# A change to a kernel

A Trainium2 kernel in Tile for eight cores. Each change is traced through the code before it is run; then its result is given, and at the end why.

## The inputs

From the reference program:

~~~python
kernel_name = 'mk_macaron_d1_jaxref_r4_e87e2b'
~~~

The reference program's inputs, by name, type and shape, before any split over the cores:

~~~text
L0_attn_x: bfloat16 [16, 512, 256]
L0_attn_Wq: bfloat16 [256, 1024]
L0_attn_bq: bfloat16 [1024]
L0_attn_Wkv: bfloat16 [256, 2048]
L0_attn_bkv: bfloat16 [2048]
L0_attn_Wo: bfloat16 [1024, 256]
L0_attn_bo: bfloat16 [256]
L0_ffn_slot_query: bfloat16 [1, 16, 256]
L0_ffn_d_Wq: bfloat16 [256, 256]
L0_ffn_d_Wk: bfloat16 [256, 256]
L0_ffn_d_Wv: bfloat16 [256, 256]
L0_ffn_d_Wo: bfloat16 [256, 256]
L0_ffn_d_bq: bfloat16 [256]
L0_ffn_d_bk: bfloat16 [256]
L0_ffn_d_bv: bfloat16 [256]
L0_ffn_d_bo: bfloat16 [256]
L0_ffn_c_Wq: bfloat16 [256, 256]
L0_ffn_c_Wk: bfloat16 [256, 256]
L0_ffn_c_Wv: bfloat16 [256, 256]
L0_ffn_c_Wo: bfloat16 [256, 256]
L0_ffn_c_bq: bfloat16 [256]
L0_ffn_c_bk: bfloat16 [256]
L0_ffn_c_bv: bfloat16 [256]
L0_ffn_c_bo: bfloat16 [256]
L0_ffn_e_ln_g: bfloat16 [16, 256]
L0_ffn_e_ln_b: bfloat16 [16, 256]
L0_ffn_e_W1: bfloat16 [16, 256, 1024]
L0_ffn_e_b1: bfloat16 [16, 1024]
L0_ffn_e_Wg: bfloat16 [16, 256, 1024]
L0_ffn_e_bg: bfloat16 [16, 1024]
L0_ffn_e_W2: bfloat16 [16, 1024, 256]
L0_ffn_e_b2: bfloat16 [16, 256]
~~~

## The kernel

This version passes the check below.

~~~python
import contextlib
import numpy as np
import ml_dtypes
import concourse.bass as bass
from concourse import mybir
from concourse.replica_groups import get_cc_xor_peer_info
F32 = mybir.dt.float32
BF16 = mybir.dt.bfloat16
F16 = mybir.dt.float16
ACT = mybir.ActivationFunctionType
ALU = mybir.AluOpType
AX = mybir.AxisListType
GROUPS = [list(range(8))]
EXP_SET = "natural_log_exp_and_others"
ALL8 = ("core_a", "core_b", "hbm")
def input_shard_spec():
    spec = {"L0_attn_x": (ALL8, None, None)}
    for n, nd in (("ln_g", 2), ("ln_b", 2), ("W1", 3), ("b1", 2), ("Wg", 3), ("bg", 2), ("W2", 3), ("b2", 2)):
        spec["L0_ffn_e_" + n] = (ALL8,) + (None,) * (nd - 1)
    return spec
C_ID, C_NEG, C_BDM, C_SEL, C_FIRST = np.cumsum([0, 128, 128, 8, 16]).tolist()
C_BS, C_OBD, C_EX, C_CAUS, C_COS, C_SIN, C_END = np.cumsum([C_FIRST, 512, 128, 1024, 128, 512, 512]).tolist()
def _consts():
    p = np.arange(128)
    c = np.zeros((128, C_END), np.float32)
    c[:, C_ID:C_NEG] = np.eye(128)
    c[:, C_NEG:C_BDM] = -np.eye(128)
    c[:, C_BDM:C_SEL] = (p[:, None] // 16) == np.arange(8)[None, :]
    c[:, C_SEL:C_FIRST] = (p[:, None] % 16) == np.arange(16)[None, :]
    c[:, C_BS:C_OBD] = p[:, None] == np.arange(512)[None, :] // 16
    c[:, C_OBD:C_EX] = (p[:, None] // 16) == (p[None, :] // 16)
    c[:, C_CAUS:C_COS] = p[:, None] <= p[None, :]
    ang = (10000.0 ** (-2.0 * (p % 32) / 64.0))[:, None] * np.arange(512)[None, :]
    c[:, C_COS:C_SIN] = np.cos(ang)
    c[:, C_SIN:C_END] = np.where((p % 64) < 32, -1.0, 1.0)[:, None] * np.sin(ang)
    ex = c[:, C_EX:C_CAUS].reshape(128, 4, 2, 8, 16)
    for t in range(4):
        for i in range(2):
            for h in range(8):
                ex[t * 16 + 8 * i + h, t, i, h, :] = -1.0
    return c.astype(ml_dtypes.bfloat16)
class Bank:
    def __init__(self, tc):
        self.tc, self.first = tc, None
    def mm(self, out, lhsT, rhs, stop=False):
        nc = self.tc.nc
        i = nc.tensor.matmul(out, lhsT=lhsT, rhs=rhs, start=self.first is None, stop=stop, skip_group_check=True)
        if self.first is None:
            self.first = i
        else:
            self.tc.add_manual_dep(
                i.ins, self.first.ins.name,
                mybir.DependencyInfo(mybir.DependencyClass.NoSync, mybir.DependencyReason.DATA),
                reason="bank clear first",
            )
        return i
def kernel(tc, ins, outs):
    nc = tc.nc
    out = outs[0]
    I = {k[3:]: v.ap() if hasattr(v, "ap") and callable(v.ap) else v for k, v in ins.items()}
    consts_d = nc.inline_tensor(_consts(), name="consts")
    with tc.sbuf_pool(name="w", bufs=1) as W, tc.sbuf_pool(name="a", bufs=1) as A, \
            tc.sbuf_pool(name="tl", bufs=2) as TL, tc.sbuf_pool(name="t", bufs=1) as T, \
            tc.psum_pool(name="ps", bufs=2) as PS, contextlib.ExitStack() as stack:
        def big():
            return PS.tile([128, 2, 512], F32, name="s", bufs=2)
        def otile():
            return PS.tile([128, 2, 512], F32, name="o", bufs=1)
        def gt(shape, dt=F32):
            return PS.tile(shape, dt, name="g", bufs=2)
        def bank():
            return Bank(tc)
        nc.scalar.preload_act_table_set(EXP_SET)
        x0 = A.tile([128, 8, 256], BF16, name="x0")
        xd = I["attn_x"].rearrange("b (t p) d -> p (b t) d", p=128)
        cst = W.tile([128, C_END], BF16, name="cst")
        def load2(name, cols, eng):
            t = W.tile([128, 2, cols], BF16, name="w_" + name)
            eng.dma_start(out=t[:], in_=I[name].rearrange("(k p) n -> p k n", p=128))
            return t
        R_DQ, R_DV, R_DBO, R_N1 = 0, 2, 4, 6
        R_G, R_B, R_B2, R_CQ, R_CK, R_CV, R_BQ, R_BK, R_BV, R_N = (6 + np.cumsum([0, 4, 4, 4, 2, 2, 2, 8, 8, 8])).tolist()
        stg1 = A.tile([R_N1, 128], BF16, name="stg1")
        stg = A.tile([R_N - R_N1, 128], BF16, name="stg")
        cols = lambda nm: I[nm].rearrange("(r c) -> r c", c=128)
        ecols = lambda nm: I[nm].rearrange("e (r c) -> (e r) c", c=128)
        SY = nc.sync
        SY.dma_start(out=x0[:, 0:4, :], in_=xd[:, 0:4, :])
        SY.dma_start(out=cst[:, 0:C_FIRST], in_=consts_d[:, 0:C_FIRST])
        dWk = load2("ffn_d_Wk", 256, SY)
        slot = A.tile([16, 256], BF16, name="slot")
        SY.dma_start(out=slot[:], in_=I["ffn_slot_query"].rearrange("o s d -> (o s) d"))
        SY.dma_start(out=stg1[R_DQ:R_DQ + 2, :], in_=cols("ffn_d_bq"))
        dWq = load2("ffn_d_Wq", 256, SY)
        SY.dma_start(out=stg1[R_DV:R_DV + 2, :], in_=cols("ffn_d_bv"))
        SY.dma_start(out=stg1[R_DBO:R_DBO + 2, :], in_=cols("ffn_d_bo"))
        SY.dma_start(out=x0[:, 4:8, :], in_=xd[:, 4:8, :])
        dWv = load2("ffn_d_Wv", 256, SY)
        dWo = load2("ffn_d_Wo", 256, SY)
        for r0, n, src in ((R_G, 4, ecols("ffn_e_ln_g")), (R_B, 4, ecols("ffn_e_ln_b")), (R_B2, 4, ecols("ffn_e_b2")),
                           (R_CQ, 2, cols("ffn_c_bq")), (R_CK, 2, cols("ffn_c_bk")), (R_CV, 2, cols("ffn_c_bv")),
                           (R_BQ, 8, cols("attn_bq")), (R_BK, 16, cols("attn_bkv"))):
            SY.dma_start(out=stg[r0 - R_N1:r0 - R_N1 + n, :], in_=src)
        cWq = load2("ffn_c_Wq", 256, SY)
        eb = W.tile([32, 128], BF16, name="eb")
        SY.dma_start(out=eb[0:16, :], in_=ecols("ffn_e_b1"))
        SY.dma_start(out=eb[16:32, :], in_=ecols("ffn_e_bg"))
        SY.dma_start(out=cst[:, C_BS:C_OBD], in_=consts_d[:, C_BS:C_OBD])
        eW1 = W.tile([128, 2, 2, 1024], BF16, name="eW1")
        eWg = W.tile([128, 2, 2, 1024], BF16, name="eWg")
        eW2 = W.tile([128, 2, 8, 256], BF16, name="eW2")
        SY.dma_start(out=eW1[:], in_=I["ffn_e_W1"].rearrange("e (k p) f -> p e k f", p=128))
        SY.dma_start(out=eWg[:], in_=I["ffn_e_Wg"].rearrange("e (k p) f -> p e k f", p=128))
        cbo = A.tile([128, 256], BF16, name="cbo")
        SY.dma_start(out=cbo[:], in_=I["ffn_c_bo"].partition_broadcast(128))
        SY.dma_start(out=eW2[:], in_=I["ffn_e_W2"].rearrange("e (k p) f -> p e k f", p=128))
        cWk = load2("ffn_c_Wk", 256, SY)
        cWv = load2("ffn_c_Wv", 256, SY)
        cWo = load2("ffn_c_Wo", 256, SY)
        SY.dma_start(out=cst[:, C_OBD:], in_=consts_d[:, C_OBD:])
        wkv = I["attn_Wkv"].rearrange("(k p) n -> p k n", p=128)
        wqk = W.tile([128, 2, 2, 1024], BF16, name="wqk")
        SY.dma_start(out=wqk[:, 0], in_=I["attn_Wq"].rearrange("(k p) n -> p k n", p=128))
        SY.dma_start(out=wqk[:, 1], in_=wkv[:, :, 0:1024])
        aWv = W.tile([128, 2, 1024], BF16, name="aWv")
        SY.dma_start(out=aWv[:], in_=wkv[:, :, 1024:2048])
        aWo = W.tile([128, 8, 256], BF16, name="aWo")
        SY.dma_start(out=aWo[:], in_=I["attn_Wo"].rearrange("(k p) n -> p k n", p=128))
        abo = A.tile([128, 256], BF16, name="abo")
        SY.dma_start(out=abo[:], in_=I["attn_bo"].partition_broadcast(128))
        ident = cst[:, C_ID:C_NEG]
        negI = cst[:, C_NEG:C_BDM]
        bdm = cst[:, C_BDM:C_SEL]
        sel = cst[:, C_SEL:C_FIRST]
        bsel = cst[0:32, C_BS:C_OBD]
        onesBD = cst[:, C_OBD:C_EX]
        expd = cst[:, C_EX:C_CAUS].rearrange("p (t i c) -> p t i c", t=4, i=2)
        causal = cst[:, C_CAUS:C_COS]
        cosT = cst[:, C_COS:C_SIN]
        sinT = cst[:, C_SIN:C_END]
        ident16 = W.tile([128, 128], F16, name="ident16")
        ident32 = W.tile([128, 128], F32, name="ident32")
        sel32 = W.tile([128, 16], F32, name="sel32")
        nc.gpsimd.tensor_copy(out=ident32[:], in_=ident)
        nc.gpsimd.tensor_copy(out=sel32[:], in_=sel)
        nc.gpsimd.tensor_copy(out=ident16[:], in_=ident)
        epst = W.tile([128, 1], F32, name="epst")
        nc.vector.memset(epst[:], 1e-5)
        mean32 = W.tile([128, 128], F32, name="mean32")
        nc.vector.memset(mean32[:], 1.0 / 256.0)
        def split(pool, name, src, hp, eng=None, **kw):
            hi = pool.tile(list(src.shape), F16, name=name + "h", **kw)
            (eng or nc.vector.tensor_copy)(out=hi[:], in_=src)
            if not hp:
                return [hi]
            lo = pool.tile(list(src.shape), F16, name=name + "l", **kw)
            nc.vector.tensor_tensor(out=lo[:], in0=src, in1=hi[:], op=ALU.subtract)
            return [hi, lo]
        def terms(a, b):
            return [(x, y) for i, x in enumerate(a) for j, y in enumerate(b) if i + j < 2]
        def rstd_of(var_ap, n, name):
            ln = TL.tile([128, n], F32, name="ln" + name)
            p = var_ap.shape[0]
            nc.scalar.activation(out=ln[0:p], in_=var_ap, func=ACT.Ln, bias=epst[0:p, :])
            rs = TL.tile([128, n], F32, name="rs" + name)
            nc.scalar.activation(out=rs[0:p], in_=ln[0:p], func=ACT.Exp, scale=-0.5)
            return rs
        def layernorm_T(x, b, xnT, hp, pool=TL):
            st = TL.tile([128, 4, 6], F32, name="st")
            mv = TL.tile([128, 4, 2], F32, name="mv")
            for t in range(4):
                nc.vector.bn_stats(out=st[:, t, :], in_=x[:, 4 * b + t, :])
            for t in range(4):
                nc.vector.bn_aggr(out=mv[:, t, :], in_=st[:, t, :])
            rs = rstd_of(mv[:, :, 1], 4, "a")
            nb = TL.tile([128, 4], F32, name="nb")
            nc.vector.scalar_tensor_tensor(out=nb[:], in0=mv[:, :, 0], scalar=-1.0, in1=rs[:], op0=ALU.mult, op1=ALU.mult)
            dt = F32 if hp else xnT[0].dtype
            xn = pool.tile([128, 4, 256], dt, name="xn%d" % hp)
            for t in range(4):
                if t % 2 == 0:
                    nc.scalar.activation(out=xn[:, t, :], in_=x[:, 4 * b + t, :], func=ACT.Identity,
                                         bias=nb[:, t:t + 1], scale=rs[:, t:t + 1])
                else:
                    nc.vector.tensor_scalar(out=xn[:, t, :], in0=x[:, 4 * b + t, :], scalar1=rs[:, t:t + 1],
                                            scalar2=nb[:, t:t + 1], op0=ALU.mult, op1=ALU.add)
            idt = {F32: ident32, F16: ident16}.get(dt)
            idt = ident if idt is None else idt[:]
            bs = slice(b * 512, (b + 1) * 512)
            if hp:
                for k in range(2):
                    tp = gt([128, 512], F32)
                    for t in range(4):
                        nc.tensor.transpose(tp[:, t * 128:(t + 1) * 128], xn[:, t, k * 128:(k + 1) * 128], idt)
                    nc.scalar.copy(out=xnT[0][:, k, bs], in_=tp[:])
                    nc.vector.tensor_tensor(out=xnT[1][:, k, bs], in0=tp[:], in1=xnT[0][:, k, bs], op=ALU.subtract)
            else:
                tp = gt([128, 2, 512], dt)
                for t in range(4):
                    for k in range(2):
                        nc.tensor.transpose(tp[:, k, t * 128:(t + 1) * 128], xn[:, t, k * 128:(k + 1) * 128], idt)
                nc.vector.tensor_copy(out=xnT[0][:, 0, bs], in_=tp[:, 0, :])
                nc.scalar.copy(out=xnT[0][:, 1, bs], in_=tp[:, 1, :])
        def exchange(dst, src):
            with tc.collective(replica_groups=GROUPS, shared_outs=[dst[:]], sems=1) as cc:
                (recv,) = cc.sems
                inc = cc.remote_dma_broadcast_einops(dst[:], src[:], remote_sem=recv, rearrange="R p S f -> S p R f")
                cc.wait_inc(recv, inc, acquire=[dst[:]])
        B2 = range(2)
        bsl = [slice(b * 512, (b + 1) * 512) for b in B2]
        def first_attention(x, b, xnT, attn32, hp, pool, VdL):
            np_ = 2 if hp else 1
            dAp = dA[:np_]
            mx = T.tile([128, 2], F16, name="mx", bufs=2)
            PT = [(T, pool)[n].tile([128, 4, 256], F16, name="PT%d" % n, bufs=2) for n in range(np_)]
            U = T.tile([128, 2, 128], F32, name="U", bufs=2)
            def norm():
                layernorm_T(x, b, xnT, hp, pool)
            def peak():
                for i in range(2):
                    sp = gt([128, 512])
                    for k in range(2):
                        nc.tensor.matmul(sp[:], lhsT=dA[0][:, k, i * 128:(i + 1) * 128], rhs=xnT[0][:, k, bsl[b]],
                                         start=k == 0, stop=k == 1)
                    nc.vector.tensor_reduce(out=mx[:, i:i + 1], in_=sp[:], axis=AX.X, op=ALU.max)
            def values():
                for t2 in range(2):
                    vp = gt([128, 512])
                    bk = bank()
                    for tt in range(2):
                        t = t2 * 2 + tt
                        for k in range(2):
                            for n, xp_ in enumerate(xnT):
                                bk.mm(vp[:, tt * 256:(tt + 1) * 256], xp_[:, k, b * 512 + t * 128:b * 512 + (t + 1) * 128],
                                      dWv[:, k, :], stop=k == 1 and n == np_ - 1)
                    vv = vp[:].rearrange("p (t i c) -> p t i c", t=2, i=2)
                    nc.scalar.copy(out=Vd[:, b, 2 * t2:2 * t2 + 2, :, 0:128], in_=vv)
                    if hp:
                        nc.vector.tensor_tensor(out=VdL[:, b, 2 * t2:2 * t2 + 2], in0=vv,
                                                in1=Vd[:, b, 2 * t2:2 * t2 + 2, :, 0:128], op=ALU.subtract)
            def weigh():
                sb_ = big()
                for t2 in range(2):
                    bk = bank()
                    for tt in range(2):
                        t = t2 * 2 + tt
                        o_ = sb_[:, t2, tt * 256:(tt + 1) * 256]
                        for k in range(2):
                            for xp_, ap_ in terms(xnT, dAp):
                                bk.mm(o_, xp_[:, k, b * 512 + t * 128:b * 512 + (t + 1) * 128], ap_[:, k, :])
                        for i in range(2):
                            bk.mm(o_[:, i * 128:(i + 1) * 128], mx[:, i:i + 1].broadcast_to([128, 128]), negI, stop=i == 1)
                    src = sb_[:, t2, :].rearrange("p (t c) -> p t c", t=2)
                    ts_ = slice(2 * t2, 2 * t2 + 2)
                    if hp:
                        P32 = pool.tile([128, 2, 256], F32, name="P32", bufs=2)
                        nc.scalar.activation(out=P32[:], in_=src, func=ACT.Exp)
                        nc.gpsimd.tensor_copy(out=PT[0][:, ts_], in_=P32[:])
                        nc.vector.tensor_tensor(out=PT[1][:, ts_], in0=P32[:], in1=PT[0][:, ts_], op=ALU.subtract)
                    else:
                        nc.scalar.activation(out=PT[0][:, ts_], in_=src, func=ACT.Exp)
            def mix():
                op = gt([128, 2, 129])
                rr = T.tile([128, 2], F32, name="rr", bufs=2)
                bk = bank()
                for i in range(2):
                    for t in range(4):
                        for n in range(np_):
                            bk.mm(op[:, i, 0:129], PT[n][:, t, i * 128:(i + 1) * 128], Vd[:, b, t, i, :],
                                  stop=t == 3 and n == np_ - 1)
                            if hp and n == 0:
                                bk.mm(op[:, i, 0:128], PT[0][:, t, i * 128:(i + 1) * 128], VdL[:, b, t, i, :])
                nc.vector.reciprocal(out=rr[:], in_=op[:, :, 128])
                for i in range(2):
                    nc.vector.scalar_tensor_tensor(
                        out=U[:, i, :].rearrange("p (h d) -> p h d", h=8),
                        in0=op[:, i, 0:128].rearrange("p (h d) -> p h d", h=8), scalar=rr[:, i:i + 1],
                        in1=bdm.unsqueeze(2).broadcast_to([128, 8, 16]), op0=ALU.mult, op1=ALU.mult)
            def gather_heads():
                ap_ = gt([128, 2, 16])
                for i in range(2):
                    nc.tensor.matmul(ap_[:, i, :], lhsT=U[:, i, :], rhs=sel32[:], start=True, stop=True)
                for i in range(2):
                    nc.vector.tensor_scalar(out=attn32[:, i, :, b], in0=ap_[:, i, :], scalar1=bias[:, R_DV + i:R_DV + i + 1],
                                            scalar2=None, op0=ALU.add)
            return norm, peak, values, weigh, mix, gather_heads
        def send_slots(attn32, hp):
            np_ = 2 if hp else 1
            att = attn32[:].rearrange("p i s b -> p i (s b)")
            attnT = split(T, "attnT", att, True) if hp else [att]
            ops = gt([128, 2, 32])
            bk = bank()
            for k in range(2):
                for i in range(2):
                    for n in range(np_):
                        bk.mm(ops[:, k, :], dWo[:, i, k * 128:(k + 1) * 128], attnT[n][:, i, :], stop=i == 1 and n == np_ - 1)
            o_s = T.tile([128, 8, 8], F32, name="o_s")
            nc.vector.tensor_tensor(out=o_s[:].rearrange("p r (k x) -> p k r x", k=2),
                                    in0=ops[:].rearrange("p k (r x) -> p k r x", x=4),
                                    in1=dcT[:].rearrange("p r k e b -> p k r (e b)"), op=ALU.add)
            o_r = A.tile([128, 8, 8], F32, name="o_r")
            exchange(o_r, o_s)
            return o_r
        def experts(o_r, hp):
            np_ = 2 if hp else 1
            orv = o_r[:].rearrange("p r (k x) -> p r k x", k=2)
            flat = lambda t: t[:].rearrange("p r k e b -> p (r k e b)")
            zp = gt([128, 2, 2, 8, 16])
            bk = bank()
            bk.mm(zp[:].rearrange("p w e f c -> p (w e f c)"), eb[:], bsel)
            sq = T.tile([128, 8, 8], F32, name="sq")
            sqv = sq[:].rearrange("p r (k x) -> p r k x", k=2)
            nc.vector.tensor_tensor(out=sq[:], in0=o_r[:], in1=o_r[:], op=ALU.mult)
            stp = gt([128, 2, 32])
            bks = bank()
            for n, v in enumerate((orv, sqv)):
                for k in range(2):
                    bks.mm(stp[:, n, :].rearrange("p (r x) -> p r x", x=4), mean32[:], v[:, :, k, :], stop=k == 1)
            m2 = T.tile([128, 32], F32, name="m2")
            var = T.tile([128, 32], F32, name="var")
            lnv = T.tile([128, 32], F32, name="lnv")
            rs = T.tile([128, 32], F32, name="rsx")
            cg = T.tile([128, 8, 8], F32, name="cg")
            h32 = T.tile([128, 8, 8], F32, name="h32")
            u = T.tile([128, 2, 256], F32, name="u", bufs=1)
            with tc.manual_schedule(engines={mybir.EngineType.Activation}):
                nc.scalar.activation(out=m2[:], in_=stp[:, 0, :], func=ACT.Square)
                nc.vector.tensor_tensor(out=var[:], in0=stp[:, 1, :], in1=m2[:], op=ALU.subtract)
                nc.scalar.activation(out=lnv[:], in_=var[:], func=ACT.Ln, bias=epst[:])
                nc.scalar.activation(out=rs[:], in_=lnv[:], func=ACT.Exp, scale=-0.5)
                nc.scalar.preload_act_table_set("silu_and_others")
                spread = lambda a: a.rearrange("p (r x) -> p r x", x=4).unsqueeze(2).broadcast_to([128, 8, 2, 4])
                cgv = cg[:].rearrange("p r (k x) -> p r k x", k=2)
                nc.vector.tensor_tensor(out=cgv, in0=orv, in1=spread(stp[:, 0, :]), op=ALU.subtract)
                cgf = cg[:].rearrange("p r y -> p (r y)")
                nc.vector.tensor_tensor(out=cgf, in0=cgf, in1=flat(rep_["g"]), op=ALU.mult)
                nc.vector.tensor_tensor(out=cgv, in0=cgv, in1=spread(rs[:]), op=ALU.mult)
                hT = [T.tile([128, 8, 2, 2, 2], F16, name="hT%d" % n) for n in range(np_)]
                if hp:
                    hf = h32[:].rearrange("p r y -> p (r y)")
                    nc.vector.tensor_tensor(out=hf, in0=cgf, in1=flat(rep_["b"]), op=ALU.add)
                    nc.vector.tensor_copy(out=flat(hT[0]), in_=hf)
                    nc.vector.tensor_tensor(out=flat(hT[1]), in0=hf, in1=flat(hT[0]), op=ALU.subtract)
                else:
                    nc.vector.tensor_tensor(out=flat(hT[0]), in0=cgf, in1=flat(rep_["b"]), op=ALU.add)
                obT = T.tile([128, 8, 8], F32, name="obT")
                nc.gpsimd.tensor_tensor(out=obT[:].rearrange("p r y -> p (r y)"), in0=o_r[:].rearrange("p r y -> p (r y)"),
                                        in1=flat(rep_["b2"]), op=ALU.add)
                for w, Wt in enumerate((eW1, eWg)):
                    for e in range(2):
                        for f in range(8):
                            for k in range(2):
                                for n in range(np_):
                                    bk.mm(zp[:, w, e, f, :].rearrange("p (r b) -> p r b", b=2), Wt[:, e, k, f * 128:(f + 1) * 128],
                                          hT[n][:, :, k, e, :], stop=k == 1 and n == np_ - 1)
                nc.scalar.activation(out=u[:], in_=zp[:].rearrange("p w e f b -> p w (e f b)"), func=ACT.Silu)
                nc.scalar.preload_act_table_set(EXP_SET)
            ug32 = T.tile([128, 256], F32, name="ug32", bufs=1) if hp else None
            ug = [T.tile([128, 2, 8, 16], F16, name="ug%d" % n) for n in range(np_)]
            uf = lambda t: t[:].rearrange("p e f c -> p (e f c)")
            if hp:
                nc.vector.tensor_tensor(out=ug32[:], in0=u[:, 0, :], in1=u[:, 1, :], op=ALU.mult)
                nc.vector.tensor_copy(out=uf(ug[0]), in_=ug32[:])
                nc.vector.tensor_tensor(out=uf(ug[1]), in0=ug32[:], in1=uf(ug[0]), op=ALU.subtract)
            else:
                nc.vector.tensor_tensor(out=uf(ug[0]), in0=u[:, 0, :], in1=u[:, 1, :], op=ALU.mult)
            yp = gt([128, 2, 2, 16])
            bk = bank()
            for e in range(2):
                for n in range(np_):
                    for f in range(8):
                        for k in range(2):
                            bk.mm(yp[:, k, e, :], eW2[:, e, f, k * 128:(k + 1) * 128], ug[n][:, e, f, :],
                                  stop=f == 7 and n == np_ - 1)
            y_s = T.tile([128, 8, 8], F32, name="y_s")
            nc.vector.tensor_tensor(out=y_s[:].rearrange("p r (m b) -> p m r b", b=2),
                                    in0=yp[:].rearrange("p k e (r b) -> p (k e) r b", b=2),
                                    in1=obT[:].rearrange("p r (m b) -> p m r b", b=2), op=ALU.add)
            y_r = A.tile([128, 8, 8], F32, name="y_r")
            exchange(y_r, y_s)
            return y_r
        def project_q(xnT, hp):
            np_ = 2 if hp else 1
            qT = [A.tile([128, 2, 1024], F16, name="qT%d" % n) for n in range(np_)]
            for b in B2:
                for i in range(2):
                    qp = gt([128, 512])
                    for k in range(2):
                        for n in range(np_):
                            nc.tensor.matmul(qp[:], lhsT=cWq[:, k, i * 128:(i + 1) * 128], rhs=xnT[n][:, k, bsl[b]],
                                             start=k == 0 and n == 0, stop=k == 1 and n == np_ - 1)
                    bq = bias[:, R_CQ + i:R_CQ + i + 1]
                    nc.scalar.activation(out=qT[0][:, i, bsl[b]], in_=qp[:], func=ACT.Identity, bias=bq)
                    if hp:
                        nc.vector.scalar_tensor_tensor(out=qT[1][:, i, bsl[b]], in0=qp[:], scalar=bq, in1=qT[0][:, i, bsl[b]],
                                                       op0=ALU.add, op1=ALU.subtract)
            return qT
        def second_attention(y_r, qT, xres, x_out, hp, between=None):
            np_ = 2 if hp else 1
            yv = y_r[:].rearrange("p r (k x) -> p k r x", k=2)
            oT = [T.tile([128, 2, 32], F16, name="oT%d" % n) for n in range(np_)]
            ov_ = [t[:].rearrange("p k (r x) -> p k r x", x=4) for t in oT]
            nc.vector.tensor_copy(out=ov_[0], in_=yv)
            if hp:
                nc.vector.tensor_tensor(out=ov_[1], in0=yv, in1=ov_[0], op=ALU.subtract)
            kvp = gt([128, 2, 2, 32])
            bk = bank()
            for w, Wt in enumerate((cWk, cWv)):
                for i in range(2):
                    for k in range(2):
                        for n in range(np_):
                            bk.mm(kvp[:, w, i, :], Wt[:, k, i * 128:(i + 1) * 128], oT[n][:, k, :], stop=k == 1 and n == np_ - 1)
            k32 = T.tile([128, 2, 2, 16], F32 if hp else F16, name="k32")
            v16 = T.tile([128, 2, 2, 16], F16, name="v16")
            for w, r0, sc, dst in ((0, R_CK, 0.25, k32), (1, R_CV, 1.0, v16)):
                for i in range(2):
                    nc.vector.tensor_scalar(out=dst[:, i].rearrange("p b s -> p s b"),
                                            in0=kvp[:, w, i, :].rearrange("p (s b) -> p s b", b=2),
                                            scalar1=bias[:, r0 + i:r0 + i + 1], scalar2=sc, op0=ALU.add, op1=ALU.mult)
            kk = split(T, "kk", k32[:].rearrange("p i b s -> p (i b s)"), True) if hp else \
                [k32[:].rearrange("p i b s -> p (i b s)")]
            def blocks(eng, nm, src):
                t = T.tile([128, 2, 2, 128], F16, name=nm)
                eng.tensor_tensor(out=t[:].rearrange("p i b (h s) -> p (i b) h s", h=8),
                                  in0=src.rearrange("p (m s) -> p m s", s=16).unsqueeze(2).broadcast_to([128, 4, 8, 16]),
                                  in1=bdm.unsqueeze(1).unsqueeze(3).broadcast_to([128, 4, 8, 16]), op=ALU.mult)
                return t
            BDk = [blocks(nc.vector, "BDk%d" % n, kk[n][:] if hp else kk[n]) for n in range(np_)]
            BDv = blocks(nc.gpsimd, "BDv", v16[:].rearrange("p i b s -> p (i b s)"))
            VO = T.tile([128, 2, 2, 256], F16, name="VO")
            tl = {}
            def row_max(b):
                s1 = big()
                s1v = s1[:].rearrange("p a (t c) -> p (a t) c", t=2)
                for t in range(4):
                    for i in range(2):
                        nc.tensor.matmul(s1v[:, t, i * 128:(i + 1) * 128],
                                         lhsT=qT[0][:, i, b * 512 + t * 128:b * 512 + (t + 1) * 128], rhs=BDk[0][:, i, b, :],
                                         start=True, stop=True)
                    if t % 2 == 1:
                        a = t // 2
                        nc.vector.tensor_reduce(out=mx2[:, b, 32 * a:32 * a + 32],
                                                in_=s1[:, a].rearrange("p (n s) -> p n s", s=16), axis=AX.X, op=ALU.max)
            def max_T(b):
                mp = gt([128, 128], F16)
                nc.tensor.transpose(mp[:], mx2[:, b, :], ident16[:])
                mT = tl["mT", b] = T.tile([128, 128], F16, name="mT", bufs=2)
                nc.vector.tensor_copy(out=mT[:], in_=mp[:])
            def probs(b):
                P = tl["P", b] = T.tile([128, 2, 512], F16, name="PTc", bufs=2)
                s2 = big()
                for i in range(2):
                    bk = bank()
                    for bd_, q_ in terms(BDk, qT):
                        bk.mm(s2[:, i, :], bd_[:, i, b, :], q_[:, i, bsl[b]])
                    for t in range(4):
                        bk.mm(s2[:, i, t * 128:(t + 1) * 128], expd[:, t, i, :], tl["mT", b][:], stop=t == 3)
                    nc.scalar.activation(out=P[:, i, :], in_=s2[:, i, :], func=ACT.Exp)
            def v_out(b):
                vop = gt([128, 2, 256])
                for i in range(2):
                    nc.tensor.matmul(vop[:, i, :], lhsT=BDv[:, i, b, :], rhs=cWo[:, i, :], start=True, stop=True)
                nc.vector.tensor_scalar(out=VO[:, b], in0=vop[:], scalar1=0.5, scalar2=None, op0=ALU.mult)
            def normalise(b):
                P = tl["P", b]
                lp = big()
                for i in range(2):
                    nc.tensor.matmul(lp[:, i, :], lhsT=onesBD, rhs=P[:, i, :], start=True, stop=True)
                    lnl = T.tile([128, 512], F32, name="lnl", bufs=2)
                    nc.scalar.activation(out=lnl[:], in_=lp[:, i, :], func=ACT.Ln)
                    rl = T.tile([128, 512], F16, name="rl", bufs=2)
                    nc.scalar.activation(out=rl[:], in_=lnl[:], func=ACT.Exp, scale=-1.0)
                    nc.vector.tensor_tensor(out=P[:, i], in0=P[:, i], in1=rl[:], op=ALU.mult)
            def finish(b):
                xp = otile()
                for t2 in range(2):
                    bk = bank()
                    for i in range(2):
                        for tt in range(2):
                            t = 2 * t2 + tt
                            bk.mm(xp[:, t2, tt * 256:(tt + 1) * 256], tl["P", b][:, i, t * 128:(t + 1) * 128], VO[:, b, i, :],
                                  stop=i == 1)
                    sl = slice(4 * b + 2 * t2, 4 * b + 2 * t2 + 2)
                    nc.vector.tensor_tensor(out=x_out[:, sl, :], in0=xp[:, t2, :].rearrange("p (t d) -> p t d", t=2),
                                            in1=xres[:, sl, :], op=ALU.add)
            for b in B2:
                row_max(b)
                max_T(b)
            for b in B2:
                probs(b)
                v_out(b)
                normalise(b)
                finish(b)
                if b == 0 and between:
                    between()
        def addrow(name, x, row):
            r = A.tile([128, 8, 256], F32, name=name)
            for b in range(2):
                nc.gpsimd.tensor_tensor(out=r[:, 4 * b:4 * b + 4, :], in0=x[:, 4 * b:4 * b + 4, :],
                                        in1=row[:].unsqueeze(1).broadcast_to([128, 4, 256]), op=ALU.add)
            return r
        with tc.sbuf_pool(name="hp", bufs=1, reuse_waits="tile") as HP:
            sps = gt([128, 2, 16], BF16)
            for k in range(2):
                nc.tensor.transpose(sps[:, k, :], slot[:, k * 128:(k + 1) * 128], ident[0:16, 0:16])
            slotT = HP.tile([128, 2, 16], BF16, name="slotT")
            nc.vector.tensor_copy(out=slotT[:], in_=sps[:])
            wps = gt([128, 2, 256], BF16)
            for k in range(2):
                for i in range(2):
                    nc.tensor.transpose(wps[:, i, k * 128:(k + 1) * 128], dWk[:, k, i * 128:(i + 1) * 128], ident)
            dWkT = HP.tile([128, 2, 256], BF16, name="dWkT")
            nc.vector.tensor_copy(out=dWkT[:], in_=wps[:])
            bias = W.tile([128, R_N], F32, name="bias")
            bps = gt([128, R_N1], BF16)
            nc.tensor.transpose(bps[:], stg1[:], ident[0:R_N1, 0:R_N1])
            nc.vector.tensor_copy(out=bias[:, 0:R_N1], in_=bps[:])
            qps = gt([128, 2, 16])
            bk = bank()
            for i in range(2):
                for k in range(2):
                    bk.mm(qps[:, i, :], dWq[:, k, i * 128:(i + 1) * 128], slotT[:, k, :], stop=k == 1)
            qT16 = HP.tile([128, 2, 16], F32, name="qT16")
            for i in range(2):
                nc.vector.tensor_scalar(out=qT16[:, i, :], in0=qps[:, i, :], scalar1=bias[:, R_DQ + i:R_DQ + i + 1],
                                        scalar2=0.25, op0=ALU.add, op1=ALU.mult)
            BDq = HP.tile([128, 2, 128], F32, name="BDq")
            for i in range(2):
                nc.vector.tensor_tensor(
                    out=BDq[:, i, :].rearrange("p (h s) -> p h s", h=8),
                    in0=qT16[:, i, :].unsqueeze(1).broadcast_to([128, 8, 16]),
                    in1=bdm.unsqueeze(2).broadcast_to([128, 8, 16]), op=ALU.mult)
            BDq2 = split(HP, "BDq", BDq[:], True)
            aps = gt([128, 2, 256])
            bk = bank()
            for k in range(2):
                for i in range(2):
                    for n, part in enumerate(BDq2):
                        bk.mm(aps[:, k, i * 128:(i + 1) * 128], dWkT[:, i, k * 128:(k + 1) * 128], part[:, i, :], stop=n == 1)
            dA = split(W, "dA", aps[:], True)
            Vd = W.tile([128, 2, 4, 2, 129], F16, name="Vd")
            VdL = HP.tile([128, 2, 4, 2, 128], F16, name="VdL")
            nc.gpsimd.memset(Vd[:, :, :, :, 128:129].rearrange("p b t i o -> p (b t i o)"), 1.0)
            dcT = W.tile([128, 8, 2, 2, 2], F32, name="dcT")
            for k in range(2):
                nc.gpsimd.tensor_scalar(
                    out=dcT[:, :, k], in0=slotT[:, k, :].rearrange("p (r e) -> p r e", e=2).unsqueeze(3).broadcast_to([128, 8, 2, 2]),
                    scalar1=bias[:, R_DBO + k:R_DBO + k + 1], scalar2=None, op0=ALU.add)
            bps = gt([128, R_N - R_N1], BF16)
            nc.tensor.transpose(bps[:], stg[:], ident[0:R_N - R_N1, 0:R_N - R_N1])
            nc.vector.tensor_copy(out=bias[:, R_N1:R_N], in_=bps[:])
            rep_ = {}
            for nm, r0 in (("g", R_G), ("b", R_B), ("b2", R_B2)):
                rep_[nm] = W.tile([128, 8, 2, 2, 2], F32, name="rep" + nm)
                for k in range(2):
                    nc.gpsimd.tensor_copy(out=rep_[nm][:, :, k],
                                          in_=bias[:, r0 + k:r0 + 4:2].unsqueeze(1).unsqueeze(3).broadcast_to([128, 8, 2, 2]))
            mx2 = W.tile([128, 2, 128], F16, name="mx2")
            nc.gpsimd.memset(mx2[:], 0.0)
            nc.vector.tensor_scalar(out=cbo[:], in0=cbo[:], scalar1=0.5, scalar2=None, op0=ALU.mult)
            x0r = addrow("xr", x0, cbo)
            x1 = A.tile([128, 8, 256], F32, name="x1")
            xnT = [(A, HP)[n].tile([128, 2, 1024], F16, name="xnT%d" % n) for n in range(2)]
            attn32 = T.tile([128, 2, 16, 2], F32, name="attn32")
            steps = [first_attention(x0, b, xnT, attn32, True, HP, VdL) for b in B2]
            for f in zip(*steps):
                for g in f:
                    g()
            o_r = send_slots(attn32, True)
            y_r = experts(o_r, True)
            qT = project_q(xnT, True)
        x2 = A.tile([128, 8, 256], F32, name="x1")
        xn1T = A.tile([128, 2, 1024], BF16, name="xn1T")
        Rall = A.tile([128, 2, 8, 2, 4], F32, name="Rall")
        xn2T = [A.tile([128, 2, 1024], F16, name="xnT0")]
        attn16 = T.tile([128, 2, 16, 2], F16, name="attn16")
        OFF = [0, 512, 896, 1152, 1280]
        def qk_project(b, c, w, qk):
            pp = gt([128, 512])
            for k in range(2):
                nc.tensor.matmul(pp[:], lhsT=wqk[:, w, k, bass.ds(128 * c, 128)],
                                 rhs=xn1T[:, k, bass.ds(b * 512, 512)], start=k == 0, stop=k == 1)
            nc.scalar.activation(out=qk[:, w, :], in_=pp[:], func=ACT.Identity, bias=bias[:, bass.ds((R_BQ, R_BK)[w] + c, 1)])
        def swap_halves(qs, qk):
            for h in range(4):
                g = h ^ 1
                nc.sync.dma_start(out=qs[32 * h:32 * h + 32], in_=qk[32 * g:32 * g + 32])
        def rotate(qr, qk, qs):
            nc.vector.tensor_tensor(out=qk[:], in0=qk[:], in1=cosT.unsqueeze(1).broadcast_to([128, 2, 512]), op=ALU.mult)
            nc.vector.tensor_tensor(out=qs[:], in0=qs[:], in1=sinT.unsqueeze(1).broadcast_to([128, 2, 512]), op=ALU.mult)
            nc.vector.tensor_tensor(out=qr[:], in0=qk[:], in1=qs[:], op=ALU.add)
        def v_project(Va, b, t, hf):
            vp = gt([128, 512])
            for k in range(2):
                nc.tensor.matmul(vp[:], lhsT=xn1T[:, k, b * 512 + t * 128:b * 512 + (t + 1) * 128],
                                 rhs=aWv[:, k, 512 * hf:512 * hf + 512], start=k == 0, stop=k == 1)
            nc.vector.tensor_copy(out=Va[:, b, t, 8 * hf:8 * hf + 8, 0:64], in_=vp[:].rearrange("p (h d) -> p h d", h=8))
        def to_OT(dst, c, Os):
            tp = gt([128, 512], BF16)
            for i in range(4):
                nc.tensor.transpose(tp[:, i * 128:(i + 1) * 128], Os[:, i].rearrange("p h d -> p (h d)"), ident)
            nc.vector.tensor_scalar(out=dst, in0=tp[:], scalar1=bias[:, bass.ds(R_BV + c, 1)], scalar2=None, op0=ALU.add)
        def out_begin(OT, cs):
            xp = big()
            bks = [bank(), bank()]
            out_more(OT, cs, xp, bks)
            return xp, bks
        def out_more(OT, cs, xp, bks):
            for t in range(4):
                for c in cs:
                    bks[t // 2].mm(xp[:, t // 2, (t % 2) * 256:(t % 2) * 256 + 256], OT[:, c, t * 128:(t + 1) * 128], aWo[:, c, :],
                                   stop=c == 7)
        def out_end(b, xp):
            for t2 in range(2):
                sl = bass.ds(4 * b + 2 * t2, 2)
                nc.vector.tensor_tensor(out=x2[:, sl, :], in0=xp[:, t2, :].rearrange("p (t d) -> p t d", t=2),
                                        in1=x1r[:, sl, :], op=ALU.add)
        d2 = [first_attention(x2, b, xn2T, attn16, False, TL, None) for b in B2]
        with tc.sbuf_pool(name="ta", bufs=2, reuse_waits="tile") as TA:
            Va = TA.tile([128, 2, 4, 16, 65], BF16, name="Va", bufs=1)
            nc.gpsimd.memset(Va[:, :, :, :, 64:65].rearrange("p b t i o -> p (b t i o)"), 1.0)
            OTs = [TA.tile([128, 8, 512], BF16, name="OT") for _ in range(2)]
            U_ = [(b, c) for b in range(2) for c in range(8)]
            st = {}
            def proj(u, w):
                if u < 16:
                    if w == 0:
                        st["qk", u] = TA.tile([128, 2, 512], BF16, name="qk", bufs=4)
                    qk_project(*U_[u], w, st["qk", u])
                    if w == 1:
                        st["qs", u] = TA.tile([128, 2, 512], BF16, name="qs", bufs=3)
                        swap_halves(st["qs", u], st["qk", u])
            def rot(u):
                if u < 16:
                    st["qr", u] = TA.tile([128, 2, 512], BF16, name="qr", bufs=3)
                    rotate(st["qr", u], st.pop(("qk", u)), st.pop(("qs", u)))
            def scores(u, js):
                if u >= 16:
                    return
                if js[0] == 0:
                    st["P", u] = TA.tile([128, 2, 1280], BF16, name="P")
                P, qr = st["P", u], st["qr", u]
                sp = big()
                o = 0
                for j in js:
                    n = 512 - 128 * j
                    for hh in range(2):
                        nc.tensor.matmul(sp[:, hh, o:o + n], lhsT=qr[64 * hh:64 * hh + 64, 1, j * 128:(j + 1) * 128],
                                         rhs=qr[64 * hh:64 * hh + 64, 0, j * 128:512], start=True, stop=True)
                    o += n
                nc.scalar.activation(out=P[:, :, OFF[js[0]]:OFF[js[-1] + 1]], in_=sp[:, :, 0:o], func=ACT.Exp, scale=0.125)
            def mask(u, j):
                if u < 16:
                    step = OFF[j + 1] - OFF[j]
                    v = st["P", u][:, :, OFF[j]:OFF[j] + 2 * step].rearrange("p h (a c) -> p h a c", a=2)[:, :, :, 0:128] \
                        if OFF[j] + 2 * step <= 1280 else None
                    if v is None:
                        for jj in (j, j + 1):
                            v = st["P", u][:, :, OFF[jj]:OFF[jj] + 128]
                            nc.gpsimd.tensor_tensor(out=v, in0=v, in1=causal.unsqueeze(1).broadcast_to([128, 2, 128]), op=ALU.mult)
                    else:
                        nc.gpsimd.tensor_tensor(out=v, in0=v, in1=causal.unsqueeze(1).unsqueeze(1).broadcast_to([128, 2, 2, 128]),
                                                op=ALU.mult)
            def pv(u, i0, i1):
                if not 0 <= u < 16:
                    return
                b, c = U_[u]
                if i0 == 0:
                    st["o", u] = otile()
                    st["bk", u] = [bank(), bank()]
                op, P = st["o", u], st["P", u]
                for i in range(i0, i1):
                    for hh in range(2):
                        for j in range(i + 1):
                            st["bk", u][hh].mm(op[:, hh, 65 * i:65 * i + 65], P[:, hh, OFF[j] + (i - j) * 128:OFF[j] + (i - j + 1) * 128],
                                               Va[:, b, j, 2 * c + hh, :], stop=j == i)
                if i1 == 4:
                    ov = op[:, :, 0:260].rearrange("p h (i c) -> p h i c", c=65)
                    nc.vector.reciprocal(out=Rall[:, b, c], in_=ov[:, :, :, 64])
                    Os = st["Os", u] = TA.tile([128, 4, 2, 64], BF16, name="Os")
                    nc.vector.tensor_tensor(out=Os[:].rearrange("p i h d -> p h i d"), in0=ov[:, :, :, 0:64],
                                            in1=Rall[:, b, c].unsqueeze(3).broadcast_to([128, 2, 4, 64]), op=ALU.mult)
            def tr(u):
                if 0 <= u < 16:
                    b, c = U_[u]
                    to_OT(OTs[b][:, c, :], c, st.pop(("Os", u)))
                    if u == 7:
                        xp, _ = out_begin(OTs[0], range(8))
                        out_end(0, xp)
                    if u == 14:
                        st["xp"] = out_begin(OTs[1], range(7))
                    if u == 15:
                        out_more(OTs[1], (7,), *st["xp"])
                        out_end(1, st["xp"][0])
            vs = [(0, t, 0) for t in range(4)] + [(0, t, 1) for t in range(4)] + [(1, t, hf) for hf in range(2) for t in range(4)]
            def vstep(k=1):
                for _ in range(k):
                    if vs:
                        v_project(Va, *vs.pop(0))
            second_attention(y_r, qT, x0r, x1, True, lambda: layernorm_T(x1, 0, [xn1T], False))
            for u in range(3):
                proj(u, 0)
                proj(u, 1)
            vstep(4)
            rot(0)
            rot(1)
            layernorm_T(x1, 1, [xn1T], False)
            x1r = addrow("xr", x1, abo)
            def step(n):
                scores(n, (0,))
                proj(n + 3, 0)
                rot(n + 2)
                scores(n, (1,))
                mask(n, 0)
                pv(n - 1, 0, 2)
                proj(n + 3, 1)
                scores(n, (2, 3))
                mask(n, 2)
                pv(n - 1, 2, 4)
                tr(n - 2)
                vstep(2 if n < 2 else 1)
                if 0 <= n - 10 < len(d2[0]):
                    d2[0][n - 10]()
            with tc.manual_schedule(engines={mybir.EngineType.PE}):
                for n in range(18):
                    step(n)
        TG = stack.enter_context(tc.sbuf_pool(name="tg", bufs=1, reuse_waits="tile"))
        every = TG.tile([128, 8, 2048], BF16, name="every")
        for b in range(2):
            nc.gpsimd.memset(every[:, :, 1024 * b:1024 * b + 1024], 0.0)
        for f in d2[1]:
            f()
        R_ = Rall[:].rearrange("p b c h i -> p (b c h i)")
        hi_ok = TL.tile([128, 128], F32, name="hi_ok", bufs=1)
        nc.vector.tensor_scalar(out=hi_ok[:], in0=R_, scalar1=1e25, scalar2=None, op0=ALU.is_le)
        ok = TL.tile([128, 128], F32, name="ok", bufs=1)
        nc.vector.scalar_tensor_tensor(out=ok[:], in0=R_, scalar=1e-25, in1=hi_ok[:], op0=ALU.is_ge, op1=ALU.mult)
        okc = TL.tile([128, 2], F32, name="okc", bufs=1)
        nc.vector.tensor_reduce(out=okc[:, 0:1], in_=ok[:], axis=AX.X, op=ALU.min)
        nc.vector.memset(okc[:, 1:2], 1.0)
        okp = gt([128, 1])
        nc.tensor.matmul(okp[0:1, :], lhsT=okc[:, 0:1], rhs=okc[:, 1:2], start=True, stop=True)
        oki = TL.tile([1, 1], mybir.dt.int32, name="oki", bufs=1)
        nc.vector.tensor_copy(out=oki[:], in_=okp[0:1, :])
        n_ok = nc.values_load(oki[0:1, 0:1], min_val=0, max_val=128)
        with tc.If(n_ok < 128, preferred_fallthrough_block=False):
            with tc.sbuf_pool(name="tb", bufs=1) as TB:
                negm = TB.tile([128, 4, 512], F32, name="negm")
                nc.gpsimd.memset(negm[:], 0.0)
                for i in range(4):
                    nc.gpsimd.affine_select(out=negm[:, i, :], in_=negm[:, i, :], pattern=[[-1, 512]], compare_op=ALU.is_ge,
                                            fill=-3.0e38, base=128 * i, channel_multiplier=1)
                Vb = TB.tile([128, 4, 128], BF16, name="Vb")
                OT = TB.tile([128, 8, 512], BF16, name="OTb")
                qk = TB.tile([128, 2, 512], BF16, name="qkb")
                qs = TB.tile([128, 2, 512], BF16, name="qsb")
                qr = TB.tile([128, 2, 512], BF16, name="qrb")
                Os = TB.tile([128, 4, 2, 64], BF16, name="Osb")
                with tc.For_i(0, 2, 1) as b:
                    with tc.For_i(0, 8, 1) as c:
                        vp = gt([128, 512])
                        for t in range(4):
                            for k in range(2):
                                nc.tensor.matmul(vp[:, t * 128:(t + 1) * 128], lhsT=xn1T[:, k, bass.ds(b * 512 + t * 128, 128)],
                                                 rhs=aWv[:, k, bass.ds(128 * c, 128)], start=k == 0, stop=k == 1)
                        nc.vector.tensor_copy(out=Vb[:].rearrange("p t d -> p (t d)"), in_=vp[:])
                        for w in range(2):
                            qk_project(b, c, w, qk)
                        swap_halves(qs, qk)
                        rotate(qr, qk, qs)
                        for i in range(4):
                            for hh in range(2):
                                hs = slice(64 * hh, 64 * hh + 64)
                                sp = gt([128, 512])
                                nc.tensor.matmul(sp[:], lhsT=qr[hs, 0, i * 128:(i + 1) * 128], rhs=qr[hs, 1, :], start=True, stop=True)
                                sm = TB.tile([128, 512], F32, name="sm")
                                nc.vector.tensor_tensor(out=sm[:], in0=sp[:], in1=negm[:, i, :], op=ALU.add)
                                nm = TB.tile([128, 1], F32, name="nm")
                                nc.vector.tensor_reduce(out=nm[:], in_=sm[:], axis=AX.X, op=ALU.max)
                                nc.vector.tensor_scalar(out=sm[:], in0=sm[:], scalar1=nm[:], scalar2=None, op0=ALU.subtract)
                                pe = TB.tile([128, 512], F32, name="pe")
                                ls = TB.tile([128, 1], F32, name="ls")
                                nc.scalar.activation(out=pe[:], in_=sm[:], func=ACT.Exp, scale=0.125, accum_out=ls[:])
                                lr = TB.tile([128, 1], F32, name="lr")
                                nc.vector.reciprocal(out=lr[:], in_=ls[:])
                                pn = TB.tile([128, 512], BF16, name="pn")
                                nc.vector.tensor_scalar(out=pn[:], in0=pe[:], scalar1=lr[:], scalar2=None, op0=ALU.mult)
                                tp = gt([128, 512], BF16)
                                for j in range(i + 1):
                                    nc.tensor.transpose(tp[:, j * 128:(j + 1) * 128], pn[:, j * 128:(j + 1) * 128], ident)
                                pt = TB.tile([128, 512], BF16, name="pt")
                                nc.vector.tensor_copy(out=pt[:, 0:128 * (i + 1)], in_=tp[:, 0:128 * (i + 1)])
                                op = gt([128, 64])
                                for j in range(i + 1):
                                    nc.tensor.matmul(op[:], lhsT=pt[:, j * 128:(j + 1) * 128], rhs=Vb[:, j, 64 * hh:64 * hh + 64],
                                                     start=j == 0, stop=j == i)
                                nc.vector.tensor_copy(out=Os[:, i, hh, :], in_=op[:])
                        to_OT(OT[:, bass.ds(c, 1), :].rearrange("p o t -> p (o t)"), c, Os)
                    xp, _ = out_begin(OT, range(8))
                    out_end(b, xp)
                for b in B2:
                    for f in first_attention(x2, b, xn2T, attn16, False, TL, None):
                        f()
        o_r = send_slots(attn16, False)
        x2r = addrow("xr", x2, cbo)
        x3 = A.tile([128, 8, 256], BF16, name="x0")
        y_r = experts(o_r, False)
        qT = project_q(xn2T, False)
        second_attention(y_r, qT, x2r, x3, False)
        pieces = ((0, 2), (2, 4), (4, 6), (6, 8))
        with tc.collective(replica_groups=GROUPS, shared_outs=[every[:]], sems=len(pieces)) as cc:
            for (t0, t1), sem in zip(pieces, cc.sems):
                dst = every[:, :, t0 * 256:t1 * 256]
                for arm in tc.SwitchCoreId([mybir.EngineType.Pool], n=128):
                    me = arm.logical % 8
                    if me == 0:
                        if t0 == 0:
                            cc.wait_entry_barrier(synchronizes=[every[:]])
                        total = sum(bin(get_cc_xor_peer_info(arm.logical + r, r).peer_dma_mask).count("1") for r in range(1, 8))
                        cc.wait_inc(sem, total, acquire=[dst])
                    else:
                        to = get_cc_xor_peer_info(arm.logical, me)
                        cc.remote_dma(dst[:, me, :], x3[:, t0:t1, :].rearrange("p t d -> p (t d)"), remote_sem=sem,
                                      pid=to.peer_pid, routing_id=to.peer_routing_id, dma_engine_mask=to.peer_dma_mask)
        od = out.rearrange("(r b) (t p) d -> r p (b t) d", r=8, p=128)
        ev = every[:].rearrange("p r (t d) -> p r t d", d=256)
        for t0, t1 in pieces:
            nc.sync.dma_start(out=od[0, :, t0:t1], in_=x3[:, t0:t1, :])
            for t in range(t0, t1):
                nc.sync.dma_start(out=od[1:8, :, t].rearrange("r p d -> p r d"), in_=ev[:, 1:8, t])
~~~

## The check

Each version is built for the chip and then run in the instruction-level simulator with its race detector on. The run must end, and the outputs must be finite and agree with the reference within bounds. A version can fail by a data race, a semaphore race, a deadlock, NaN or inf, wrong values, a read of memory that it has not written, or a refusal by the build. The simulator fills memory that was never written with NaN and refuses most reads of bytes that still belong to an earlier tile. Tile gives a tile its slot at its first write; tiles of one tag take their slots in the order in which the code first writes them, while other ready work may be reordered; a deadlock over slots is found when the kernel is built.

## Change 1, to the kernel above

~~~diff
--- before.py
+++ after.py
@@ -726,8 +726,6 @@
                     step(n)
         TG = stack.enter_context(tc.sbuf_pool(name="tg", bufs=1, reuse_waits="tile"))
         every = TG.tile([128, 8, 2048], BF16, name="every")
-        for b in range(2):
-            nc.gpsimd.memset(every[:, :, 1024 * b:1024 * b + 1024], 0.0)
         for f in d2[1]:
             f()
         R_ = Rall[:].rearrange("p b c h i -> p (b c h i)")
~~~

### Trace

1. There is one hunk. It deletes two GpSimd memsets, `every[:, :, 0:1024]` and `every[:, :, 1024:2048]`. `every` is the only tile of pool `tg`: [128, 8, 2048] BF16, 8 × 2048 × 2 = 32768 bytes per partition. No shape, PSUM bank, semaphore count or index changes.

2. What was removed: the zeros, the tile's first write (hence its slot and the waits on earlier owners of the bytes), and two long instructions on the Pool queue. Each is examined below.

3. The zeros. Does any reader need them? The only loads are `in_=ev[:, 1:8, t]` for t = 0..7, that is rows 1..7 and columns 256t to 256t+255. Row 0 of the output comes from `x3[:, t0:t1, :]`, so `every[:, 0, :]` is never loaded.

4. Coverage of rows 1..7. Piece (0, 2): `dst = every[:, :, 0:512]`, and arms me = 1..7 send `x3[:, 0:2, :]` (512 columns) into the peer's `dst[:, me, :]`. Piece (2, 4) fills 512:1024 and piece (6, 8) fills 1536:2048. With an XOR peer mapping, core 0 receives relation r from peer r, for all seven r. Four pieces of 512 give all 2048 columns, so on core 0 no loaded byte relied on a zero.

5. Arrival order. Could a load leave before the bytes land? Arm 0 has `cc.wait_inc(sem, total, acquire=[dst])`, with its own semaphore per piece and `total` summing the mask bits over r = 1..7. The acquire names the whole `dst`, so the loads of that piece depend on this wait and not on the memset. The Trainium skill warns that an intermediate DMA count does not tell which bytes landed; here the full sum is awaited and no two pieces share a semaphore.

6. The slot. What is now the tile's first write? The collective names it: `shared_outs=[every[:]]`. The same file has a tile with no local write before its collective: `o_r = A.tile([128, 8, 8], F32, name="o_r")` followed directly by `exchange(o_r, o_s)`, whose collective takes `shared_outs=[dst[:]]`. `y_r` does likewise. So a collective's shared output can be a tile's first access.

7. Earlier owners of the bytes. `tg` opens after `hp` and `ta` close, so `every` may lie on `Va`, `OT`, `P` or `qr`. May a peer write while this core still reads them? A peer sends only after the collective's entry barrier, which rests on ready signals from every core. This core's signal must follow its release of the old tiles; the memset tied that down through a write-after-write edge. Without it, the tie is the declaration of `every[:]` in `shared_outs` together with `reuse_waits="tile"`.

8. Is that tie exercised elsewhere? The second `send_slots` makes a new `o_r` under the same tag with bufs=1. The first `o_r` was read by Vector, GpSimd and PE in `experts`, and the second is first touched by a collective. That reuse also needs the ready signal to wait for old readers, with no memset to carry it. The difference is reuse across pools rather than within a tag; the waits inside the pool are not printed, so this remains the residual risk.

9. The conditional block. Formerly `every` had its slot before `tc.If(n_ok < 128, ...)`; now it gets it after. Could pool `tb` take its bytes? `tg` was entered on `stack` before `tb` opens and stays open through it, so the pools nest and `tb` lies outside. Space does not grow. A deadlock over slots would need a second tile under `every`'s tag, and none exists.

10. Pool neighbours. The previous Pool work is the masks and the addrow for `x1r`; the next is the guarded block, then the exchange in `send_slots`, then `x2r`. `addrow` reads `x2` and `cbo`, whose producers are Vector and DMA, so its waits come from those tiles. Nothing borrowed a wait from the memsets. In the collective, Pool's remote sends read `x3`, written by Vector in `finish`, and that dependency is untouched.

11. Weighing. On core 0 no loaded value, count or covered byte changes. The riskiest new access is the peers' first remote write into `every`, on bytes previously in `ta` or `hp`; what closes it is `shared_outs=[every[:]]` and the collective's entry barrier. Should that tie fail across pools, a race would come first. The forecast is that the version passes.

Verdict before the run: it passes the check (chance of passing: 66 in 100).

### Result

The version read memory that it had not written, or went out of bounds.

~~~text
concourse.bass_interp.WorkerFailure: Worker process crashed during simulation: 2 (exit code 1), 5 (exit code 1), 6 (exit code 1)
Worker 2 raised RuntimeError: Attempt to read data for sbuf tensor every_2366 (id: 238) accessed memory that's potentially conflicting with
- Va_849 (line 620, id: 113)
- OT_851 (line 622, id: 114)
- OT_852 (line 622, id: 115)
~~~

## Why change 1 failed

Another version passed the same check. Against the failing version:

~~~diff
--- before.py
+++ after.py
@@ -801,6 +801,8 @@
                         f()
         o_r = send_slots(attn16, False)
         x2r = addrow("xr", x2, cbo)
+        for r in range(8):
+            nc.vector.memset(every[:, r, :], 0.0)
         x3 = A.tile([128, 8, 256], BF16, name="x0")
         y_r = experts(o_r, False)
         qT = project_q(xn2T, False)
~~~

The message reports a read of `every` on bytes that `Va` and both `OT` tiles of the closed pool `ta` still own. The message names no instruction, but the only reads of `every` in the code are the stores `in_=ev[:, 1:8, t]`.

The deleted memsets were this core's only writes into `every`. Afterwards the bytes arrive only by `cc.remote_dma(dst[:, me, :], ...)` from seven peers, and only on core 0; `shared_outs=[every[:]]` and the `acquire=[dst]` of `cc.wait_inc` add no local write. The deciding rule, from the check and the message, is that a read is refused while an earlier tile owns the bytes. `cc.wait_inc` executes nothing itself, and on cores 1..7 no peer's bytes land in `every`, so there the stores read bytes that `every` had never written.

The repair's `nc.vector.memset(every[:, r, :], 0.0)` covers all 8 rows, 8 × 2048 columns, before the collective. It restores the local claim and its ordering. On core 0 the zeros are never stored: peers overwrite rows 1..7, and row 0 is not loaded; cores 1..7 do load and store those of rows 1..7.

On a chip only the checker seems to object (not run). Every `Va` and `OT` read feeds `x2`, then `attn16`, `o_s` and `y_s`, and a peer's `x3` needs this core's exchanged `o_s` and `y_s`. Its late sends thus follow those reads, and on core 0 the loads await the full count.

The trace in hindsight. Step 4 went wrong: it settled the coverage of rows 1..7 for core 0 only, while the loads `in_=ev[:, 1:8, t]` run on every core. The build does accept the first access of step 6; taking `o_r` as a precedent for `every` still needed a comparison of the transfers. `exchange` uses a rearranging broadcast, a push in which 8 senders add 2 each for 16, so a core also writes one slice of its own `dst`; the other seven slices come from peers, so every core's `o_r` is filled. The final collective sums r = 1..7 only, no core writes its own `every`, and only core 0 receives.

Step 8 repeated this precedent, whose transfer reaches every core, whereas the last collective fills `every` on core 0 only; it did name reuse across pools as the residual risk. Step 7 did name `Va` and `OT` as earlier owners, but asked only whether a peer could overwrite them too early, never whether the later local read would find the bytes claimed by `every`. The stated check, which refuses a read of bytes still belonging to an earlier tile, with the deleted only local write, put that question. Step 5's wait argument holds for data arrival on core 0 but says nothing about the cores where nothing arrives. Step 11 expected a race as the first sign of trouble; the run gave a refused read instead.

To carry over. When a change removes the only local write to a tile that peers fill on some cores only and whose pool opens after others closed, check on every core who claims its reused bytes before the first local read.
